# A change to a kernel

A Trainium2 kernel in raw Bass. Each change is traced through the code before it is run; then its result is given, and at the end why.

## The inputs

The reference program's inputs, by name, type and shape:

~~~text
L0_attn_x: float32 [16, 512, 256]
L0_attn_qkv_w: float32 [256, 768]
L0_attn_qkv_b: float32 [768]
L0_attn_rq_w: float32 [256, 64]
L0_attn_rq_b: float32 [64]
L0_attn_rkv_w: float32 [256, 128]
L0_attn_rkv_b: float32 [128]
L0_attn_rout_w: float32 [64, 256]
L0_attn_rout_b: float32 [256]
L0_attn_out_w: float32 [256, 256]
L0_attn_out_b: float32 [256]
L0_attn_gl_w: float32 [16, 1]
L0_attn_gr_w: float32 [16, 1]
L0_ffn_w_up: float32 [1024, 256]
L0_ffn_w_down: float32 [256, 1024]
~~~

## The kernel

This version passes the check below. Parts that the changes do not touch are left out, as marked.

~~~python
from contextlib import ExitStack
import concourse.bass as bass
from concourse import mybir
ALU = mybir.AluOpType
ACT = mybir.ActivationFunctionType
F32 = mybir.dt.float32
BF16 = mybir.dt.bfloat16
F16 = mybir.dt.float16
X = mybir.AxisListType.X
RADD = bass.bass_isa.ReduceOp.add
P = 128
NEG = -1.0e30
EPS = 1e-5
B, S, D = 16, 512, 256
H, HD = 16, 16
LH, LHD, LAT = 4, 16, 64
LD = LH * LHD
F = 1024
NB = S // P
KT = D // P
FT = F // P
CHUNK = S // LAT
SCALE = float(HD) ** -0.5
LSCALE = float(LHD) ** -0.5
VW = HD + 2
RW = D + H
PVW = 32
QPART = (0, 0, 0, 1, 1, 2)
KPART = (0, 1, 2, 0, 1, 0)
ROWS = HD * len(QPART)
EXC = ROWS
MAXR = ROWS + 1
KA, KB = ROWS + 1, ROWS + 3
GQ = 64
BAND = GQ + P
HG = H // 4
NU = HG * NB
NPT = 3
NM = NB * H // 2
NR = 3
TRAIL = 2
NP_VEC, NF_VEC = 6, 14
X_T, QK, LAT_IN, LAT_SCORES, VALUES, LAT_V, LAT_T, REMOTE = 0, 1, 5, 6, 8, 12, 13, 15
NSTEP_P = REMOTE + NB
GATE, MIX, MIX_T, OUT, NORM, XN_T, UP = 0, 1, 2, 3, 4, 5, 6
END = UP + FT
SECOND_HALF = (
# ... lines 48 to 53 left out
STEPS_P = [k for phase, k in SECOND_HALF if phase == "P"]
assert sorted(STEPS_P) == list(range(NSTEP_P))
assert [k for phase, k in SECOND_HALF if phase == "F"] == list(range(END + 1))
STAT_AT = 3
FIRST_HALF = NU + 2
P_RESULTS = {X_T: [0, 1], LAT_IN: [6, 7], LAT_V: [14, 15]}
# ... lines 60 to 62 left out
P_ORDER = [r for k in STEPS_P for r in P_RESULTS[k]]
P_PER = [len(P_ORDER[b::4]) for b in range(4)]
def order_of_work():
    order = []
# ... lines 67 to 75 left out
            order.append(("T", 1))
    return order + [("O", HG - 1)] + [("F", k) for k in range(15)]
WORK_ALL = order_of_work()
WORK_A = [x for x in WORK_ALL if x[0] in "AT"]
WORK_LAST = [x for x in WORK_ALL if x[0] in "OF"]
WORK_PER = [len(WORK_ALL[b::2]) for b in range(2)]
class Seq:
    def __init__(self, i, par, half):
        self.i, self.par, self.half = i, par, half
        self.known = isinstance(i, int)
        self.first = self.known and i == 0
        self.last = self.known and i == B - 1
        self.exists = not self.known or i < B
    def next(self):
        return Seq(self.i + 1, 1 - self.par, self.half + self.par)
    def before(self):
        return Seq(self.i - 1, 1 - self.par, self.half - (1 - self.par))
    def second_next(self):
        return Seq(self.i + 2, self.par, self.half + 1)
def count(s, per, k):
    return s.i * per + (k + 1)
def work_use(s, phase, k):
    if phase in "AT" and s.first:
        at = WORK_A.index((phase, k))
        return at % 2, at // 2
    at = (WORK_LAST if s.last and phase in "OF" else WORK_ALL).index((phase, k))
    slot = at % 2
    before = len(WORK_A[slot::2])
    if phase in "AT":
        before -= WORK_PER[slot]
    return slot, s.i * WORK_PER[slot] + (before + at // 2)
def p_use(s, result):
    at = P_ORDER.index(result)
    return at % 4, s.i * P_PER[at % 4] + at // 4
def score_use(s, u):
    return u % 2, s.i * (NU // 2) + u // 2
def over_sequences(eng, body):
    body(Seq(0, 0, 0))
    body(Seq(1, 1, 0))
    with eng.Fori(1, B // 2 - 1) as pair:
        body(Seq(pair * 2, 0, pair))
        body(Seq(pair * 2 + 1, 1, pair))
    body(Seq(B - 2, 0, B // 2 - 1))
    body(Seq(B - 1, 1, B // 2 - 1))
def build(nc, x, qkv_w, qkv_b, rq_w, rq_b, rkv_w, rkv_b, rout_w, rout_b, out_w, out_b, gl_w, gr_w,
          w_up, w_down, out):
    with ExitStack() as ctx:
        def sb(name, shape, dt=F32):
            return ctx.enter_context(nc.sbuf_tensor(name, shape, dt))
        def sem(name):
            return ctx.enter_context(nc.semaphore(name))
        ident = sb("ident", [P, P])
        identb = sb("identb", [P, P], BF16)
# ... lines 129 to 150 left out
        wup_t = sb("wup_t", [P, KT, F], F16)
        wdn_t = sb("wdn_t", [P, FT, D], F16)
        alpha = sb("alpha", [P, 8])
# ... lines 154 to 157 left out
        parts = sb("parts", [P, 3, 4, S], BF16)
        Qs = [sb(f"Qs{k}", [P, H, S], BF16) for k in range(2)]
        Ks = [sb(f"Ks{k}", [P, H, P + S], BF16) for k in range(2)]
        Vp = sb("Vp", [P, 2, NB, H * VW + PVW - VW])
# ... lines 162 to 172 left out
        gate = sb("gate", [P, 5, NB, H])
# ... lines 174 to 180 left out
        hbuf = sb("hbuf", [P, 2, S])
        hsq = sb("hsq", [P, 2, S])
# ... lines 183 to 190 left out
        work = ctx.enter_context(nc.psum_tensor("work", [P, 2, 512], F32))
        scores = ctx.enter_context(nc.psum_tensor("scores", [P, 2, 2, 512], F32))
        oacc = ctx.enter_context(nc.psum_tensor("oacc", [P, 2, 512], F32))
        parts_dram = nc.dram_tensor("parts_scratch", [3, 2 * D, S], BF16, kind="Internal").ap()
        nmax_dram = nc.dram_tensor("nmax_scratch", [2, H, S], BF16, kind="Internal").ap()
        passed = sem("passed")
        w_in = sem("w_in")
        consts = sem("consts")
        alpha_part = sem("alpha_part")
        alpha_all = sem("alpha_all")
        tern = sem("tern")
        tern_T = sem("tern_T")
        wt_done = sem("wt_done")
        prep_done = sem("prep_done")
        q_consts = sem("q_consts")
        pool_chain = sem("pool_chain")
# ... lines 207 to 249 left out
        y2_ready = sem("y2_ready")
        y2_vec = sem("y2_vec")
        ssq_mean = sem("ssq_mean")
        hroot = sem("hroot")
        y_ready = sem("y_ready")
        y_out = sem("y_out")
        block = ctx.enter_context(nc.Block())
        def p_bank(bank):
            return scores[:, bank // 2, bank % 2, :]
        def natural(stack, k):
            v = stack[:, :, :].rearrange("p h n -> p (h n)").bitcast(F32)
            if k == 0:
                return v[:, 0:FT * D]
            return v[:, FT * D:FT * D + KT * F]
        nat = [natural(Qs[0], k) for k in range(2)]
        ternary = [natural(Qs[1], k) for k in range(2)]
        below = parts[:, :, :, :].rearrange("p j t n -> p (j t n)").bitcast(F32)[:, 0:FT * D]
        def rows_of_all(v, n):
            return bass.AP(v.tensor, v.offset, [[0, P], [1, n]])
        loads = [
            (nat[0].rearrange("p (t d) -> p t d", t=FT), w_up.rearrange("(t p) d -> p t d", p=P)),
            (nat[1].rearrange("p (t f) -> p t f", t=KT), w_down.rearrange("(t p) f -> p t f", p=P)),
            (wqk[:, :, :], qkv_w[:, 0:2 * D].rearrange("(t p) n -> p t n", p=P)),
# ... lines 273 to 280 left out
            (brem[:, 0:D], rows_of_all(rout_b, D)),
            (bout[:, :], rows_of_all(out_b, D)),
            (glb[:, :], rows_of_all(gl_w, HD)),
            (grb[:, :], rows_of_all(gr_w, HD)),
        ] + [(wv[:, t, :, 0:HD], qkv_w[t * P:(t + 1) * P, 2 * D:3 * D].rearrange("p (h d) -> p h d", h=H))
             for t in range(KT)]
        W_ALL = 16 * len(loads)
        def wait_alone(eng, semaphore, value):
            eng.wait_ge(semaphore, value)
            eng.sem_inc(passed, 1)
        @block.sync
        def _(sp):
            xs = x.rearrange("s (b p) d -> s p b d", p=P)
            outs = out.rearrange("s (b p) d -> s p b d", p=P)
            def of_seq(t, i):
                return t[i] if isinstance(i, int) else t[bass.ds(i, 1)].squeeze(0)
            def load_x(s):
                if not s.first:
                    for t in range(KT):
                        bank, k = p_use(s.before(), t)
                        wait_alone(sp, p_full[bank], k + 1)
                sp.dma_start(xtok[:, :, :], of_seq(xs, s.i)).then_inc(x_in, 16)
            def load_xres(s):
                if not s.first:
                    for t in range(2):
                        slot, k = work_use(s.before(), "F", 2 + t)
                        wait_alone(sp, w_taken[slot], k + 1)
                sp.dma_start(xres[:, :, :], of_seq(xs, s.i)).then_inc(xres_in, 16)
            def restack(s):
                if not s.first:
                    wait_alone(sp, stacks_in[1 - s.par], (s.half + s.par) * (16 * 2 * len(QPART)))
                for j in range(3):
                    wait_alone(sp, (part0, part1, part2)[j], count(s, 4, 3))
                    sp.dma_start(parts_dram[j].rearrange("(t p) n -> p t n", p=P), parts[:, j, :, :]
                                 ).then_inc(parts_out, 16)
                if isinstance(s.i, int) and s.i < 2:
                    wait_alone(sp, q_consts, 1)
                else:
                    wait_alone(sp, pv_done, count(s, NU, -NU - 1))
                wait_alone(sp, parts_out, count(s, 1, 0) * 48)
                for r in range(len(QPART)):
                    rows = slice(HD * r, HD * r + HD)
                    sp.dma_start(Qs[s.par][rows, :, :],
                                 parts_dram[QPART[r], 0:D].rearrange("(h d) n -> d h n", d=HD)
                                 ).then_inc(stacks_in[s.par], 16)
                    sp.dma_start(Ks[s.par][rows, :, P:P + S],
                                 parts_dram[KPART[r], D:2 * D].rearrange("(h d) n -> d h n", d=HD)
                                 ).then_inc(stacks_in[s.par], 16)
            def move_max(s):
                for t in range(2):
                    slot, k = work_use(s, "T", t)
                    wait_alone(sp, w_taken[slot], k + 1)
                if not s.first:
                    wait_alone(sp, nmax_in[1 - s.par], (s.half + s.par) * 16)
                sp.dma_start(nmax_dram.rearrange("j h n -> h j n"), nmaxT[:, :, :]).then_inc(nmax_out, 16)
                wait_alone(sp, nmax_out, count(s, 1, 0) * 16)
                sp.dma_start(Qs[s.par][MAXR:MAXR + 2, :, :], nmax_dram).then_inc(nmax_in[s.par], 16)
            def store_before(s):
                wait_alone(sp, y_ready, count(s, NB, -1))
                sp.dma_start(of_seq(outs, s.i - 1), ytok[:, :, :]).then_inc(y_out, 16)
            def body(s):
                later = s.second_next()
                if later.exists:
                    load_x(later)
                load_xres(s)
                if not s.first:
                    store_before(s)
                if not s.last:
                    move_max(s.next())
                if later.exists:
                    restack(later)
            with nc.allow_non_contiguous_dma(reason="bias columns, a few hundred elements"):
                for dst, src in loads:
                    sp.dma_start(dst, src).then_inc(w_in, 16)
            load_x(Seq(0, 0, 0))
            load_x(Seq(1, 1, 0))
            restack(Seq(0, 0, 0))
            restack(Seq(1, 1, 0))
            move_max(Seq(0, 0, 0))
            over_sequences(sp, body)
            store_before(Seq(B, 0, B // 2))
            sp.wait_ge(y_out, 16 * B)
        @block.gpsimd
        def _(pool):
            links = [0]
            def link(ins):
                links[0] += 1
                ins.then_inc(pool_chain, 1)
                pool.wait_ge(pool_chain, links[0])
            pool.wait_ge(w_in, W_ALL)
            link(pool.memset(ones_col[:, :], 1.0))
            link(pool.memset(power[:, 0, :], -0.5))
            link(pool.memset(power[:, 1, :], 0.5))
            link(pool.memset(ident[:, :], 0.0))
            link(pool.memset(mask_edge[:, :, :], 0.0))
            link(pool.memset(mask_first[:, :], 0.0))
            link(pool.memset(lat_mask[:, :, :], 0.0))
            link(pool.memset(diag_mask[:, :, :], 1.0))
            link(pool.memset(dead[:, :, :], 0.0))
            link(pool.memset(live[:, :, :], 1.0))
            link(pool.memset(Vp[:, :, :, :], 0.0))
            link(pool.memset(wv[:, :, :, HD:VW], 0.0))
            link(pool.memset(bv[:, :, HD:VW], 1.0))
            for k in range(2):
                link(pool.memset(Ks[k][0:ROWS, :, 0:P], 0.0))
                link(pool.memset(Ks[k][ROWS:P, :, :], 1.0))
                link(pool.memset(Ks[k][EXC:EXC + 1, :, :], 0.0))
                link(pool.memset(Ks[k][EXC:EXC + 1, :, :].rearrange("p h (b c) -> p h b c", c=P)[:, :, :, 0:1],
                                 NEG))
            link(pool.affine_select(out=ident[:, :], in_=ident[:, :], compare_op=ALU.not_equal, fill=1.0,
                                    base=0, pattern=[[-1, P]], channel_multiplier=1))
            link(pool.tensor_copy(identb[:, :], ident[:, :]))
            for g in range(P // GQ):
                rows = slice(g * GQ, (g + 1) * GQ)
                link(pool.affine_select(out=mask_edge[rows, 0, :], in_=mask_edge[rows, 0, :],
                                        compare_op=ALU.is_ge, fill=NEG, base=0,
                                        pattern=[[1, GQ]], channel_multiplier=-1))
                link(pool.affine_select(out=mask_edge[rows, 1, :], in_=mask_edge[rows, 1, :],
# ... lines 399 to 414 left out
                                        pattern=[[-LHD, LH], [0, LAT]], channel_multiplier=1))
                link(pool.affine_select(out=diag_mask[rows, :, :], in_=diag_mask[rows, :, :],
                                        compare_op=ALU.is_ge, fill=0.0, base=LHD - 1,
                                        pattern=[[LHD, LH], [0, LAT]], channel_multiplier=-1))
            link(pool.memset(dead[0:1, 0, :], 1.0))
            pool.memset(live[0:CHUNK, 0, :], 0.0).then_inc(consts, 1)
            pool.wait_ge(alpha_part, 1)
            pool.partition_all_reduce(alpha[:, 4:6], alpha[:, 2:4], P, RADD).then_inc(alpha_all, 1)
            pool.wait_ge(wt_done, 2)
            for k in range(2):
                link(pool.memset(Qs[k][ROWS:P, :, :], 0.0))
                link(pool.memset(Qs[k][EXC:EXC + 1, :, :].rearrange("p h (b c) -> p h b c", c=P)[:, :, :, 0:1],
                                 1.0))
            pool.sem_inc(q_consts, 1)
            def p_step(s, k):
                if QK <= k < QK + 4:
                    t = k - QK
                    pool.wait_ge(part1, count(s, 4, t))
                    if t == 0 and not s.first:
                        pool.wait_ge(parts_out, count(s, 1, -1) * 48)
                    pool.tensor_tensor(parts[:, 2, t, :], qk_rest[:, t % 2, :], parts[:, 1, t, :],
                                       ALU.subtract).then_inc(part2, 1)
            def mask(s, u):
                pt = Pt[:, u % NPT, :, :]
# ... lines 439 to 442 left out
                if u % NB < NB - 1:
                    ins = pool.affine_select(out=pt[:, :, P:2 * P], in_=pt[:, :, P:2 * P],
                                             compare_op=ALU.is_ge, fill=0.0, base=0,
                                             pattern=[[0, 4], [-1, P]], channel_multiplier=1)
                ins.then_inc(masked, 1)
            def f_step(s, k):
                if k == GATE:
                    pool.wait_ge(gate_g, count(s, 1, 0))
                    for b in range(NB):
                        rv = rem[:, s.par, b, 0:D].rearrange("p (h d) -> p h d", h=H)
                        ins = pool.tensor_tensor(rv, rv, gate[:, 2, b, :].unsqueeze(2).to_broadcast([P, H, HD]),
                                                 ALU.mult)
                    ins.then_inc(rem_part, 1)
                if k == OUT:
                    pool.wait_ge(var_ready, count(s, 1, 0))
                    pool.tensor_tensor(rs[:, 0:2, :], rs[:, 3:5, :], power[:, :, :], ALU.pow
                                       ).then_inc(rstd_ready, 1)
                if UP <= k < END:
                    t = k - UP
                    pool.wait_ge(h_hi_ready, count(s, FT, t))
                    if t >= NR:
                        pool.wait_ge(down_done, count(s, FT, t - NR))
                    pool.tensor_tensor(h_lo[:, t % NR, :], hbuf[:, t % 2, :], h_hi[:, t % NR, :],
                                       ALU.subtract).then_inc(h_lo_ready, 1)
                if k == END:
                    pool.wait_ge(ssq_mean, count(s, 1, 0))
                    pool.tensor_tensor(rs[:, 2, :], rs[:, 3, :], power[:, 1, :], ALU.pow).then_inc(hroot, 1)
            def add_bias(s, b):
                if b == 0:
                    pool.wait_ge(xres_in, count(s, 1, 0) * 16)
                pool.tensor_tensor(xres[:, b, :], xres[:, b, :], bout[:, :], ALU.add).then_inc(xres_done, 1)
            def finish_before(s):
                pool.wait_ge(var2_ready, count(s, 1, -1))
                pool.tensor_tensor(rs[:, 0, :], rs[:, 3, :], power[:, 0, :], ALU.pow).then_inc(rstd2_ready, 1)
# ... lines 477 to 483 left out
                later = s.second_next()
                for phase, k in SECOND_HALF:
                    if phase == "F":
                        f_step(s, k)
                    elif later.exists:
                        p_step(later, k)
            for s in (Seq(0, 0, 0), Seq(1, 1, 0)):
                for k in STEPS_P:
                    p_step(s, k)
            over_sequences(pool, body)
            finish_before(Seq(B, 0, B // 2))
        @block.scalar
        def _(act):
            def p_step(s, k):
                if k == X_T:
                    for t in range(KT):
                        bank, n = p_use(s, t)
                        act.wait_ge(p_full[bank], n + 1)
                        if not s.first:
                            for b in range(NB):
                                last, m = p_use(s.before(), 10 + b)
                                act.wait_ge(p_full[last], m + 1)
                        nc.scalar.activation(xT[:, t, :], p_bank(bank), ACT.Copy).then_inc(p_taken[bank], 1)
                if QK <= k < QK + 4:
                    t = k - QK
                    bank, n = p_use(s, 2 + t)
                    act.wait_ge(p_full[bank], n + 1)
                    if t == 0 and not s.first:
                        act.wait_ge(parts_out, count(s, 1, -1) * 48)
                    nc.scalar.activation(parts[:, 0, t, :], p_bank(bank), ACT.Identity,
                                         bias=bqk[:, t:t + 1]).then_inc(part0, 1)
                if QK < k <= QK + 4:
                    t = k - QK - 1
                    bank, n = p_use(s, 2 + t)
                    act.wait_ge(p_taken[bank], n + 1)
                    nc.scalar.activation(parts[:, 1, t, :], qk_rest[:, t % 2, :], ACT.Copy).then_inc(part1, 1)
                if LAT_SCORES <= k < LAT_SCORES + 2:
                    b2 = k - LAT_SCORES
                    bank, n = p_use(s, 8 + b2)
                    act.wait_ge(p_taken[bank], n + 1)
                    lp = lat_p[:, 2 * b2:2 * b2 + 2, :, :].rearrange("p b h l -> p (b h l)")
                    nc.scalar.activation(lp, lp, ACT.Exp, scale=LSCALE).then_inc(lat_exp, 1)
                if k == LAT_V:
                    for t in range(2):
                        bank, n = p_use(s, 14 + t)
                        act.wait_ge(p_full[bank], n + 1)
                        nc.scalar.activation(rvr[:, t, :], p_bank(bank)[:, 0:RW], ACT.Copy
                                             ).then_inc(p_taken[bank], 1)
                if LAT_T <= k < LAT_T + 2:
                    t = k - LAT_T
                    bank, n = p_use(s, 16 + t)
                    act.wait_ge(p_full[bank], n + 1)
                    nc.scalar.activation(lat_pT[:, 2 * t:2 * t + 2, :, :].rearrange("p b t n -> p (b t n)"),
                                         p_bank(bank), ACT.Copy).then_inc(p_taken[bank], 1)
            def max_high(s, t):
                slot, k = work_use(s, "T", t)
                act.wait_ge(w_full[slot], k + 1)
                if t == 0 and not s.first:
                    act.wait_ge(nmax_out, count(s, 1, -1) * 16)
                nc.scalar.activation(nmaxT[:, 0, 2 * P * t:2 * P * (t + 1)], work[0:H, slot, 0:2 * P],
                                     ACT.Copy).then_inc(nmax_hi, 1)
            def copy_o(s, hg):
                act.wait_ge(pv_done, count(s, NU, NB * hg + NB - 1))
                if hg > 0:
                    slot, k = work_use(s, "O", hg - 1)
                    act.wait_ge(w_full[slot], k + 1)
                nc.scalar.activation(oT[:, :], oacc[:, hg % 2, :], ACT.Copy).then_inc(oT_ready, 1)
# ... lines 551 to 562 left out
            def f_step(s, k):
                if k == GATE:
                    act.wait_ge(gate_z, count(s, 1, 0))
                    nc.scalar.activation(gate[:, 1, :, :], gate[:, 0, :, :], ACT.Exp, scale=-1.0
                                         ).then_inc(gate_e, 1)
                if k == MIX_T:
                    for t in range(KT):
                        slot, n = work_use(s, "F", t)
                        act.wait_ge(w_full[slot], n + 1)
                        nc.scalar.activation(mixT[:, t, :], work[:, slot, :], ACT.Copy
                                             ).then_inc(w_taken[slot], 1)
                if k == NORM:
                    for b in range(NB):
                        act.wait_ge(x1_ready, count(s, NB, b))
                        nc.scalar.activation(xn[:, b, :], x1[:, b, :], ACT.Copy, scale=rs[:, 2, b:b + 1]
                                             ).then_inc(xn_ready, 1)
                if k == XN_T:
                    for t in range(KT):
                        slot, n = work_use(s, "F", 4 + t)
                        act.wait_ge(w_full[slot], n + 1)
                        nc.scalar.activation(xnT[:, 0, t, :], work[:, slot, :], ACT.Copy).then_inc(xn_hi, 1)
                if UP <= k < END:
                    t = k - UP
                    slot, n = work_use(s, "F", 6 + t)
                    act.wait_ge(w_full[slot], n + 1)
                    if t >= 2:
                        act.wait_ge(h_lo_ready, count(s, FT, t - 2))
                        act.wait_ge(h_sq, count(s, FT, t - 2))
                    nc.scalar.activation(hbuf[:, t % 2, :], work[:, slot, :], ACT.Gelu
                                         ).then_inc(w_taken[slot], 1)
                    act.wait_ge(w_taken[slot], n + 1)
                    if t >= 3:
                        act.wait_ge(h_added, count(s, FT - 1, t - 3))
                    nc.scalar.activation(h_sum[:, :] if t == 0 else hsq[:, t % 2, :], hbuf[:, t % 2, :],
                                         ACT.Square).then_inc(h_sq, 1)
            def body(s):
# ... lines 599 to 609 left out
                for phase, k in SECOND_HALF:
                    if phase == "F":
                        f_step(s, k)
                    elif later.exists:
                        p_step(later, k)
            act.wait_ge(w_in, W_ALL)
            for s in (Seq(0, 0, 0), Seq(1, 1, 0)):
                for k in STEPS_P:
                    p_step(s, k)
            for t in range(2):
                max_high(Seq(0, 0, 0), t)
            over_sequences(act, body)
        @block.vector
        def _(dve):
            links = [0]
            def link(ins):
                links[0] += 1
                ins.then_inc(vec_chain, 1)
                dve.wait_ge(vec_chain, links[0])
            dve.wait_ge(w_in, W_ALL)
            sums = gate[:, 0:2, :, :].rearrange("p k b h -> p k (b h)")
            for k in range(2):
                link(nc.vector.tensor_reduce(sums[:, k, :], nat[k].rearrange("p (a n) -> p a n", a=NB * H), X,
                                             ALU.add, apply_absolute_value=True))
            nc.vector.tensor_reduce(alpha[:, 2:4], sums, X, ALU.add).then_inc(alpha_part, 1)
            dve.wait_ge(alpha_all, 1)
            nc.vector.tensor_scalar(alpha[:, 0:2], alpha[:, 4:6], 0.5 / (F * D), None, ALU.mult)
            link(nc.vector.tensor_scalar(alpha[:, 6:8], alpha[:, 4:6], -0.5 / (F * D), None, ALU.mult))
            for k in range(2):
                link(nc.vector.tensor_scalar(below, nat[k], alpha[:, 6 + k:7 + k], None, ALU.is_lt))
                nc.vector.scalar_tensor_tensor(out=ternary[k], in0=nat[k], scalar=alpha[:, k:k + 1],
                                               in1=below, op0=ALU.is_gt, op1=ALU.subtract).then_inc(tern, 1)
                dve.wait_ge(tern, k + 1)
            dve.wait_ge(consts, 1)
            tmp = ytok[:, 0, :].rearrange("p (h d) -> p h d", h=H)
            gl3 = glb[:, :].unsqueeze(1).to_broadcast([P, H, HD])
            gr3 = grb[:, :].unsqueeze(1).to_broadcast([P, H, HD])
            rem3 = brem[:, 0:D].rearrange("p (h d) -> p h d", h=H)
            wro3 = wro[LD:2 * LD, 0:D].rearrange("p (h d) -> p h d", h=H)
            for w3, o in [(wv[:, t, :, 0:HD], wv[:, t, :, HD + 1:VW]) for t in range(KT)] + \
                         [(bv[:, :, 0:HD], bv[:, :, HD + 1:VW])]:
                link(nc.vector.tensor_tensor(tmp, w3, gl3, ALU.mult))
                link(nc.vector.tensor_reduce(o, tmp, X, ALU.add))
            link(nc.vector.tensor_tensor(tmp, rem3, gr3, ALU.mult))
            link(nc.vector.tensor_reduce(brem[:, D:RW], tmp, X, ALU.add))
            link(nc.vector.tensor_tensor(tmp[LD:2 * LD], wro3, gr3[LD:2 * LD], ALU.mult))
            nc.vector.tensor_reduce(wro[LD:2 * LD, D:RW], tmp[LD:2 * LD], X, ALU.add).then_inc(prep_done, 1)
            for k in range(2):
                dve.wait_ge(tern_T, k + 1)
                for a in range(2):
                    for b in range(2):
                        if k == 0:
                            ins = nc.vector.tensor_copy(wup_t[:, a, 512 * b:512 * b + 512], scores[:, a, b, :])
                        else:
                            ins = nc.vector.tensor_copy(wdn_t[:, 4 * b:4 * b + 4, a * P:(a + 1) * P],
                                                        scores[:, a, b, :].rearrange("p (t n) -> p t n", n=P))
                ins.then_inc(wt_done, 1)
            p_links = [0]
            f_links = [0]
            def p_mark(ins):
                p_links[0] += 1
                ins.then_inc(p_vec, 1)
            def p_done(s, ins):
                p_mark(ins)
                dve.wait_ge(p_vec, count(s, NP_VEC, p_links[0] - 1))
            def p_step(s, k):
                def take(u):
                    bank, n = p_use(s, u)
                    dve.wait_ge(p_full[bank], n + 1)
                    return bank, n
# ... lines 680 to 688 left out
                if QK <= k < QK + 4:
# ... lines 690 to 694 left out
                    nc.vector.scalar_tensor_tensor(out=qk_rest[:, t % 2, :], in0=p_bank(bank),
                                                   scalar=bqk[:, t:t + 1], in1=parts[:, 0, t, :],
                                                   op0=ALU.add, op1=ALU.subtract).then_inc(p_taken[bank], 1)
                if k == LAT_IN:
                    bank, n = take(6)
# ... lines 700 to 763 left out
                def mark(ins):
                    f_links[0] += 1
                    ins.then_inc(f_vec, 1)
                def sync():
                    dve.wait_ge(f_vec, count(s, NF_VEC, f_links[0] - 1))
                def done(ins):
                    mark(ins)
                    sync()
                def take(u):
                    slot, n = work_use(s, "F", u)
                    dve.wait_ge(w_full[slot], n + 1)
                    return slot, n
# ... lines 776 to 866 left out
            def finish_before(s, u):
                if u == 0:
                    dve.wait_ge(y2_ready, count(s, 1, -1))
                if u < NB:
                    nc.vector.bn_stats(stats[:, u, :], ytok[:, u, :]).then_inc(y2_vec, 1)
                if u == NB:
                    wait_alone(dve, y2_vec, count(s, NB + 1, -2))
                    for b in range(NB):
                        ins = nc.vector.bn_aggr(mv[:, b, :], stats[:, b, :])
                    ins.then_inc(y2_vec, 1)
                    dve.wait_ge(y2_vec, count(s, NB + 1, -1))
                    nc.vector.tensor_scalar(rs[:, 3, :], mv[:, :, 1], EPS, None, ALU.add).then_inc(var2_ready, 1)
                if NB + 2 <= u < 2 * NB + 2:
                    b = u - NB - 2
                    if b == 0:
                        dve.wait_ge(rstd2_ready, count(s, 1, -1))
                    nc.vector.tensor_scalar(ytok[:, b, :], ytok[:, b, :], mv[:, b, 0:1], rs[:, 0, b:b + 1],
                                            ALU.subtract, ALU.mult).then_inc(y_ready, 1)
            def body(s):
                for u in range(FIRST_HALF):
# ... lines 887 to 897 left out
                later = s.second_next()
                for phase, k in SECOND_HALF:
                    if phase == "F":
                        f_step(s, k)
                    elif later.exists:
                        p_step(later, k)
            for s in (Seq(0, 0, 0), Seq(1, 1, 0)):
                for k in STEPS_P:
                    p_step(s, k)
            for phase, k in WORK_A:
                (maxima if phase == "A" else max_low)(Seq(0, 0, 0), k)
            over_sequences(dve, body)
            for u in range(2 * NB + 2):
                finish_before(Seq(B, 0, B // 2), u)
        @block.tensor
        def _(pe):
            pe.wait_ge(w_in, W_ALL)
            pe.wait_ge(consts, 1)
            for k in range(2):
                pe.wait_ge(tern, k + 1)
                if k:
                    pe.wait_ge(wt_done, 1)
                for a in range(2):
                    for b in range(2):
                        for c in range(4):
                            t = 4 * b + c
                            src = ternary[0][:, t * D + a * P:t * D + (a + 1) * P] if k == 0 else \
                                ternary[1][:, a * F + t * P:a * F + (t + 1) * P]
                            mm = nc.tensor.transpose(scores[:, a, b, c * P:(c + 1) * P], src, ident[:, :])
                mm.then_inc(tern_T, 1)
            pe.wait_ge(wt_done, 2)
            pe.wait_ge(prep_done, 1)
            def work_bank(s, phase, u):
                slot, k = work_use(s, phase, u)
                if not (isinstance(k, int) and k == 0):
                    pe.wait_ge(w_taken[slot], k)
                return slot
            def bank_p(s, u):
# ... lines 936 to 940 left out
                return bank
            def product(out, lhs, rhs, n=KT):
                for t in range(n):
                    mm = nc.tensor.matmul(out, lhs(t), rhs(t), start=(t == 0), stop=(t == n - 1))
                return mm
            def p_taken_by(s, *us):
                for u in us:
                    bank, n = p_use(s, u)
                    pe.wait_ge(p_taken[bank], n + 1)
            def p_step(s, k):
                if k == X_T:
                    pe.wait_ge(x_in, count(s, 1, 0) * 16)
                    for t in range(KT):
                        bank = bank_p(s, t)
                        for b in range(NB):
                            mm = nc.tensor.transpose(p_bank(bank)[:, b * P:(b + 1) * P],
                                                     xtok[:, b, t * P:(t + 1) * P], ident[:, :])
                        mm.then_inc(p_full[bank], 1)
                if k == QK:
                    p_taken_by(s, 0, 1)
# ... lines 961 to 1094 left out
            def f_step(s, k):
# ... lines 1096 to 1135 left out
                if k == END:
                    for f in range(FT - TRAIL, FT):
                        if f == FT - 1:
                            pe.wait_ge(h_added, count(s, FT - 1, FT - 2))
                            slot = work_bank(s, "F", 14)
                            for b in range(NB):
                                mm = nc.tensor.matmul(work[:, slot, b:b + 1], h_sum[:, b * P:(b + 1) * P],
                                                      ones_col[:, :], start=True, stop=True)
                            mm.then_inc(w_full[slot], 1)
                        down(s, f)
            def body(s):
# ... lines 1147 to 1162 left out
                later = s.second_next()
                for phase, k in SECOND_HALF:
                    if phase == "F":
                        f_step(s, k)
                    elif later.exists:
                        p_step(later, k)
            for s in (Seq(0, 0, 0), Seq(1, 1, 0)):
                for k in STEPS_P:
                    p_step(s, k)
            for phase, k in WORK_A:
                (max_scores if phase == "A" else maxima_T)(Seq(0, 0, 0), k)
            over_sequences(pe, body)
INPUTS = ["L0_attn_x", "L0_attn_qkv_w", "L0_attn_qkv_b", "L0_attn_rq_w", "L0_attn_rq_b", "L0_attn_rkv_w",
          "L0_attn_rkv_b", "L0_attn_rout_w", "L0_attn_rout_b", "L0_attn_out_w", "L0_attn_out_b",
          "L0_attn_gl_w", "L0_attn_gr_w", "L0_ffn_w_up", "L0_ffn_w_down"]
def kernel(**inputs):
    import numpy as np
    import concourse.bacc as bacc
    from concourse.bass_utils import run_bass_kernel_spmd
    nc = bacc.Bacc("TRN2", target_bir_lowering=False, num_devices=1)
    arrays, args = {}, []
    for name in INPUTS:
        a = np.ascontiguousarray(inputs[name])
        arrays[name] = a
        args.append(nc.dram_tensor(name, a.shape, mybir.dt.from_np(a.dtype), kind="ExternalInput").ap())
    out = nc.dram_tensor("y", (B, S, D), F32, kind="ExternalOutput").ap()
    build(nc, *args, out)
    r = run_bass_kernel_spmd(nc, [arrays], core_ids=[0])
    return r.results[0]["y"]
~~~

## The check

Each version is built for the chip and then run in the instruction-level simulator with its race detector on. The run must end, and the outputs must be finite and agree with the reference within bounds. A version can fail by a data race, a semaphore race, a deadlock, NaN or inf, wrong values, a read of memory that it has not written, or a refusal by the build. The simulator fills memory that was never written with NaN and refuses most reads of bytes that still belong to an earlier tile.

## Change 1, to the kernel above

~~~diff
--- before.py
+++ after.py
@@ -1,4 +1,5 @@
 from contextlib import ExitStack
+import numpy as np
 import concourse.bass as bass
 from concourse import mybir
 ALU = mybir.AluOpType
@@ -79,6 +80,20 @@
 WORK_A = [x for x in WORK_ALL if x[0] in "AT"]
 WORK_LAST = [x for x in WORK_ALL if x[0] in "OF"]
 WORK_PER = [len(WORK_ALL[b::2]) for b in range(2)]
+def order_of_prologue():
+    order = []
+    for k in STEPS_P:
+        order.append(("P0", k))
+        order += [("W", j) for j, after in enumerate(TERNARY_AFTER) if after == k]
+    order += [("W", 2), ("W", 3)]
+    rest = list(WORK_A)
+    for n, k in enumerate(STEPS_P):
+        order.append(("P1", k))
+        if n >= 4:
+            order, rest = order + rest[:3], rest[3:]
+    return order + rest
+TERNARY_AFTER = (QK + 3, VALUES + 3)
+PROLOGUE = order_of_prologue()
 class Seq:
     def __init__(self, i, par, half):
         self.i, self.par, self.half = i, par, half
@@ -195,6 +210,8 @@
         nmax_dram = nc.dram_tensor("nmax_scratch", [2, H, S], BF16, kind="Internal").ap()
         passed = sem("passed")
         w_in = sem("w_in")
+        ff_in = sem("ff_in")
+        ones_set = sem("ones_set")
         consts = sem("consts")
         alpha_part = sem("alpha_part")
         alpha_all = sem("alpha_all")
@@ -253,17 +270,17 @@
         hroot = sem("hroot")
         y_ready = sem("y_ready")
         y_out = sem("y_out")
+        START = {"P0": Seq(0, 0, 0), "P1": Seq(1, 1, 0)}
         block = ctx.enter_context(nc.Block())
         def p_bank(bank):
             return scores[:, bank // 2, bank % 2, :]
-        def natural(stack, k):
-            v = stack[:, :, :].rearrange("p h n -> p (h n)").bitcast(F32)
-            if k == 0:
-                return v[:, 0:FT * D]
-            return v[:, FT * D:FT * D + KT * F]
-        nat = [natural(Qs[0], k) for k in range(2)]
-        ternary = [natural(Qs[1], k) for k in range(2)]
-        below = parts[:, :, :, :].rearrange("p j t n -> p (j t n)").bitcast(F32)[:, 0:FT * D]
+        nat_all = Qs[1][:, :, :].rearrange("p h n -> p (h n)").bitcast(F32)
+        nat = nat_all[:, 0:FT * D], nat_all[:, FT * D:FT * D + KT * F]
+        ternary = [t[:, :, :].rearrange("p k n -> p (k n)").bitcast(BF16) for t in (hbuf, hsq)]
+        below = Vp[:, 1, :, :].rearrange("p b n -> p (b n)").bitcast(BF16)[:, 0:FT * D]
+        def in_pairs(stack):
+            return stack[:, :, :].bitcast(F32)
+        ONE_PAIR = float(np.array([0x3F803F80], np.uint32).view(np.float32)[0])
         def rows_of_all(v, n):
             return bass.AP(v.tensor, v.offset, [[0, P], [1, n]])
         loads = [
@@ -284,7 +301,8 @@
             (grb[:, :], rows_of_all(gr_w, HD)),
         ] + [(wv[:, t, :, 0:HD], qkv_w[t * P:(t + 1) * P, 2 * D:3 * D].rearrange("p (h d) -> p h d", h=H))
              for t in range(KT)]
-        W_ALL = 16 * len(loads)
+        ff_loads, loads = loads[:2], loads[2:]
+        W_ALL, W_FF = 16 * len(loads), 16 * len(ff_loads)
         def wait_alone(eng, semaphore, value):
             eng.wait_ge(semaphore, value)
             eng.sem_inc(passed, 1)
@@ -313,8 +331,8 @@
                     wait_alone(sp, (part0, part1, part2)[j], count(s, 4, 3))
                     sp.dma_start(parts_dram[j].rearrange("(t p) n -> p t n", p=P), parts[:, j, :, :]
                                  ).then_inc(parts_out, 16)
-                if isinstance(s.i, int) and s.i < 2:
-                    wait_alone(sp, q_consts, 1)
+                if s.known and s.i < 2:
+                    wait_alone(sp, q_consts, s.i + 1)
                 else:
                     wait_alone(sp, pv_done, count(s, NU, -NU - 1))
                 wait_alone(sp, parts_out, count(s, 1, 0) * 48)
@@ -350,9 +368,11 @@
                 if later.exists:
                     restack(later)
             with nc.allow_non_contiguous_dma(reason="bias columns, a few hundred elements"):
+                load_x(Seq(0, 0, 0))
                 for dst, src in loads:
                     sp.dma_start(dst, src).then_inc(w_in, 16)
-            load_x(Seq(0, 0, 0))
+                for dst, src in ff_loads:
+                    sp.dma_start(dst, src).then_inc(ff_in, 16)
             load_x(Seq(1, 1, 0))
             restack(Seq(0, 0, 0))
             restack(Seq(1, 1, 0))
@@ -367,29 +387,22 @@
                 links[0] += 1
                 ins.then_inc(pool_chain, 1)
                 pool.wait_ge(pool_chain, links[0])
-            pool.wait_ge(w_in, W_ALL)
+            link(pool.memset(ident[:, :], 0.0))
+            link(pool.affine_select(out=ident[:, :], in_=ident[:, :], compare_op=ALU.not_equal, fill=1.0,
+                                    base=0, pattern=[[-1, P]], channel_multiplier=1))
+            link(pool.tensor_copy(identb[:, :], ident[:, :]))
+            pool.sem_inc(consts, 1)
             link(pool.memset(ones_col[:, :], 1.0))
             link(pool.memset(power[:, 0, :], -0.5))
             link(pool.memset(power[:, 1, :], 0.5))
-            link(pool.memset(ident[:, :], 0.0))
             link(pool.memset(mask_edge[:, :, :], 0.0))
             link(pool.memset(mask_first[:, :], 0.0))
             link(pool.memset(lat_mask[:, :, :], 0.0))
             link(pool.memset(diag_mask[:, :, :], 1.0))
             link(pool.memset(dead[:, :, :], 0.0))
             link(pool.memset(live[:, :, :], 1.0))
-            link(pool.memset(Vp[:, :, :, :], 0.0))
             link(pool.memset(wv[:, :, :, HD:VW], 0.0))
             link(pool.memset(bv[:, :, HD:VW], 1.0))
-            for k in range(2):
-                link(pool.memset(Ks[k][0:ROWS, :, 0:P], 0.0))
-                link(pool.memset(Ks[k][ROWS:P, :, :], 1.0))
-                link(pool.memset(Ks[k][EXC:EXC + 1, :, :], 0.0))
-                link(pool.memset(Ks[k][EXC:EXC + 1, :, :].rearrange("p h (b c) -> p h b c", c=P)[:, :, :, 0:1],
-                                 NEG))
-            link(pool.affine_select(out=ident[:, :], in_=ident[:, :], compare_op=ALU.not_equal, fill=1.0,
-                                    base=0, pattern=[[-1, P]], channel_multiplier=1))
-            link(pool.tensor_copy(identb[:, :], ident[:, :]))
             for g in range(P // GQ):
                 rows = slice(g * GQ, (g + 1) * GQ)
                 link(pool.affine_select(out=mask_edge[rows, 0, :], in_=mask_edge[rows, 0, :],
@@ -418,13 +431,16 @@
                                         pattern=[[LHD, LH], [0, LAT]], channel_multiplier=-1))
             link(pool.memset(dead[0:1, 0, :], 1.0))
             pool.memset(live[0:CHUNK, 0, :], 0.0).then_inc(consts, 1)
-            pool.wait_ge(alpha_part, 1)
-            pool.partition_all_reduce(alpha[:, 4:6], alpha[:, 2:4], P, RADD).then_inc(alpha_all, 1)
-            pool.wait_ge(wt_done, 2)
-            for k in range(2):
-                link(pool.memset(Qs[k][ROWS:P, :, :], 0.0))
+            def exclude_k(k):
+                link(pool.memset(in_pairs(Ks[k])[EXC:EXC + 1], 0.0))
+                link(pool.memset(Ks[k][EXC:EXC + 1, :, :].rearrange("p h (b c) -> p h b c", c=P)[:, :, :, 0:1],
+                                 NEG))
+            def exclude_q(k):
                 link(pool.memset(Qs[k][EXC:EXC + 1, :, :].rearrange("p h (b c) -> p h b c", c=P)[:, :, :, 0:1],
                                  1.0))
+            pool.wait_ge(ones_set, 1)
+            exclude_k(0)
+            exclude_q(0)
             pool.sem_inc(q_consts, 1)
             def p_step(s, k):
                 if QK <= k < QK + 4:
@@ -467,6 +483,19 @@
                 if k == END:
                     pool.wait_ge(ssq_mean, count(s, 1, 0))
                     pool.tensor_tensor(rs[:, 2, :], rs[:, 3, :], power[:, 1, :], ALU.pow).then_inc(hroot, 1)
+            def w_step(j):
+                if j == 0:
+                    pool.wait_ge(alpha_part, 1)
+                    pool.partition_all_reduce(alpha[:, 4:6], alpha[:, 2:4], P, RADD).then_inc(alpha_all, 1)
+                    pool.wait_ge(alpha_all, 1)
+                if j == 1:
+                    pool.wait_ge(ones_set, 2)
+                    exclude_k(1)
+                    pool.wait_ge(tern, 2)
+                    link(pool.memset(Vp[:, :, :, H * VW:], 0.0))
+                    link(pool.memset(in_pairs(Qs[1])[ROWS:P], 0.0))
+                    exclude_q(1)
+                    pool.sem_inc(q_consts, 1)
             def add_bias(s, b):
                 if b == 0:
                     pool.wait_ge(xres_in, count(s, 1, 0) * 16)
@@ -487,9 +516,11 @@
                         f_step(s, k)
                     elif later.exists:
                         p_step(later, k)
-            for s in (Seq(0, 0, 0), Seq(1, 1, 0)):
-                for k in STEPS_P:
-                    p_step(s, k)
+            for phase, k in PROLOGUE:
+                if phase == "W":
+                    w_step(k)
+                elif phase in ("P0", "P1"):
+                    p_step(START[phase], k)
             over_sequences(pool, body)
             finish_before(Seq(B, 0, B // 2))
         @block.scalar
@@ -613,11 +644,11 @@
                     elif later.exists:
                         p_step(later, k)
             act.wait_ge(w_in, W_ALL)
-            for s in (Seq(0, 0, 0), Seq(1, 1, 0)):
-                for k in STEPS_P:
-                    p_step(s, k)
-            for t in range(2):
-                max_high(Seq(0, 0, 0), t)
+            for phase, k in PROLOGUE:
+                if phase == "T":
+                    max_high(Seq(0, 0, 0), k)
+                elif phase in ("P0", "P1"):
+                    p_step(START[phase], k)
             over_sequences(act, body)
         @block.vector
         def _(dve):
@@ -626,21 +657,12 @@
                 links[0] += 1
                 ins.then_inc(vec_chain, 1)
                 dve.wait_ge(vec_chain, links[0])
+            nc.vector.memset(in_pairs(Qs[0])[ROWS:P], 0.0)
+            for k in range(2):
+                nc.vector.memset(in_pairs(Ks[k])[0:ROWS, :, 0:P // 2], 0.0)
+                nc.vector.memset(in_pairs(Ks[k])[ROWS:P], ONE_PAIR).then_inc(ones_set, 1)
             dve.wait_ge(w_in, W_ALL)
-            sums = gate[:, 0:2, :, :].rearrange("p k b h -> p k (b h)")
-            for k in range(2):
-                link(nc.vector.tensor_reduce(sums[:, k, :], nat[k].rearrange("p (a n) -> p a n", a=NB * H), X,
-                                             ALU.add, apply_absolute_value=True))
-            nc.vector.tensor_reduce(alpha[:, 2:4], sums, X, ALU.add).then_inc(alpha_part, 1)
-            dve.wait_ge(alpha_all, 1)
-            nc.vector.tensor_scalar(alpha[:, 0:2], alpha[:, 4:6], 0.5 / (F * D), None, ALU.mult)
-            link(nc.vector.tensor_scalar(alpha[:, 6:8], alpha[:, 4:6], -0.5 / (F * D), None, ALU.mult))
-            for k in range(2):
-                link(nc.vector.tensor_scalar(below, nat[k], alpha[:, 6 + k:7 + k], None, ALU.is_lt))
-                nc.vector.scalar_tensor_tensor(out=ternary[k], in0=nat[k], scalar=alpha[:, k:k + 1],
-                                               in1=below, op0=ALU.is_gt, op1=ALU.subtract).then_inc(tern, 1)
-                dve.wait_ge(tern, k + 1)
-            dve.wait_ge(consts, 1)
+            dve.wait_ge(consts, 2)
             tmp = ytok[:, 0, :].rearrange("p (h d) -> p h d", h=H)
             gl3 = glb[:, :].unsqueeze(1).to_broadcast([P, H, HD])
             gr3 = grb[:, :].unsqueeze(1).to_broadcast([P, H, HD])
@@ -654,16 +676,37 @@
             link(nc.vector.tensor_reduce(brem[:, D:RW], tmp, X, ALU.add))
             link(nc.vector.tensor_tensor(tmp[LD:2 * LD], wro3, gr3[LD:2 * LD], ALU.mult))
             nc.vector.tensor_reduce(wro[LD:2 * LD, D:RW], tmp[LD:2 * LD], X, ALU.add).then_inc(prep_done, 1)
-            for k in range(2):
-                dve.wait_ge(tern_T, k + 1)
-                for a in range(2):
-                    for b in range(2):
-                        if k == 0:
-                            ins = nc.vector.tensor_copy(wup_t[:, a, 512 * b:512 * b + 512], scores[:, a, b, :])
-                        else:
-                            ins = nc.vector.tensor_copy(wdn_t[:, 4 * b:4 * b + 4, a * P:(a + 1) * P],
-                                                        scores[:, a, b, :].rearrange("p (t n) -> p t n", n=P))
-                ins.then_inc(wt_done, 1)
+            def w_step(j):
+                if j == 0:
+                    dve.wait_ge(ff_in, W_FF)
+                    sums = gate[:, 0:2, :, :].rearrange("p k b h -> p k (b h)")
+                    for k in range(2):
+                        link(nc.vector.tensor_reduce(sums[:, k, :],
+                                                     nat[k].rearrange("p (a n) -> p a n", a=NB * H), X,
+                                                     ALU.add, apply_absolute_value=True))
+                    nc.vector.tensor_reduce(alpha[:, 2:4], sums, X, ALU.add).then_inc(alpha_part, 1)
+                if j == 1:
+                    dve.wait_ge(alpha_all, 1)
+                    nc.vector.tensor_scalar(alpha[:, 0:2], alpha[:, 4:6], 0.5 / (F * D), None, ALU.mult)
+                    link(nc.vector.tensor_scalar(alpha[:, 6:8], alpha[:, 4:6], -0.5 / (F * D), None, ALU.mult))
+                    for k in range(2):
+                        link(nc.vector.tensor_scalar(below, nat[k], alpha[:, 6 + k:7 + k], None, ALU.is_lt))
+                        nc.vector.scalar_tensor_tensor(out=ternary[k], in0=nat[k], scalar=alpha[:, k:k + 1],
+                                                       in1=below, op0=ALU.is_gt, op1=ALU.subtract
+                                                       ).then_inc(tern, 1)
+                        dve.wait_ge(tern, k + 1)
+                if j >= 2:
+                    dve.wait_ge(tern_T, j - 1)
+                    for a in range(2):
+                        for b in range(2):
+                            if j == 2:
+                                ins = nc.vector.tensor_copy(wup_t[:, a, 512 * b:512 * b + 512],
+                                                            (work, oacc)[a][:, b, :])
+                            else:
+                                ins = nc.vector.tensor_copy(
+                                    wdn_t[:, 4 * b:4 * b + 4, a * P:(a + 1) * P],
+                                    (work, oacc)[a][:, b, :].rearrange("p (t n) -> p t n", n=P))
+                    ins.then_inc(wt_done, 1)
             p_links = [0]
             f_links = [0]
             def p_mark(ins):
@@ -901,32 +944,33 @@
                         f_step(s, k)
                     elif later.exists:
                         p_step(later, k)
-            for s in (Seq(0, 0, 0), Seq(1, 1, 0)):
-                for k in STEPS_P:
-                    p_step(s, k)
-            for phase, k in WORK_A:
-                (maxima if phase == "A" else max_low)(Seq(0, 0, 0), k)
+            for phase, k in PROLOGUE:
+                if phase == "W":
+                    w_step(k)
+                elif phase in ("P0", "P1"):
+                    p_step(START[phase], k)
+                else:
+                    (maxima if phase == "A" else max_low)(Seq(0, 0, 0), k)
             over_sequences(dve, body)
             for u in range(2 * NB + 2):
                 finish_before(Seq(B, 0, B // 2), u)
         @block.tensor
         def _(pe):
-            pe.wait_ge(w_in, W_ALL)
-            pe.wait_ge(consts, 1)
-            for k in range(2):
-                pe.wait_ge(tern, k + 1)
-                if k:
-                    pe.wait_ge(wt_done, 1)
-                for a in range(2):
-                    for b in range(2):
-                        for c in range(4):
-                            t = 4 * b + c
-                            src = ternary[0][:, t * D + a * P:t * D + (a + 1) * P] if k == 0 else \
-                                ternary[1][:, a * F + t * P:a * F + (t + 1) * P]
-                            mm = nc.tensor.transpose(scores[:, a, b, c * P:(c + 1) * P], src, ident[:, :])
-                mm.then_inc(tern_T, 1)
-            pe.wait_ge(wt_done, 2)
-            pe.wait_ge(prep_done, 1)
+            def w_step(j):
+                if j >= 2:
+                    k = j - 2
+                    pe.wait_ge(tern, k + 1)
+                    if k:
+                        pe.wait_ge(wt_done, 1)
+                    for a in range(2):
+                        for b in range(2):
+                            for c in range(4):
+                                t = 4 * b + c
+                                src = ternary[0][:, t * D + a * P:t * D + (a + 1) * P] if k == 0 else \
+                                    ternary[1][:, a * F + t * P:a * F + (t + 1) * P]
+                                mm = nc.tensor.matmul((work, oacc)[a][:, b, c * P:(c + 1) * P], src,
+                                                      identb[:, :], start=True, stop=True)
+                    mm.then_inc(tern_T, 1)
             def work_bank(s, phase, u):
                 slot, k = work_use(s, phase, u)
                 if not (isinstance(k, int) and k == 0):
@@ -1166,17 +1210,27 @@
                         f_step(s, k)
                     elif later.exists:
                         p_step(later, k)
-            for s in (Seq(0, 0, 0), Seq(1, 1, 0)):
-                for k in STEPS_P:
-                    p_step(s, k)
-            for phase, k in WORK_A:
-                (max_scores if phase == "A" else maxima_T)(Seq(0, 0, 0), k)
+            for phase, k in PROLOGUE:
+                if phase == "W":
+                    w_step(k)
+                elif phase in ("P0", "P1"):
+                    if (phase, k) == ("P0", X_T):
+                        pe.wait_ge(consts, 1)
+                    if (phase, k) == ("P0", QK):
+                        pe.wait_ge(w_in, W_ALL)
+                        pe.wait_ge(consts, 2)
+                    if (phase, k) == ("P0", VALUES):
+                        pe.wait_ge(prep_done, 1)
+                    p_step(START[phase], k)
+                else:
+                    if (phase, k) == ("A", 0):
+                        pe.wait_ge(wt_done, 2)
+                    (max_scores if phase == "A" else maxima_T)(Seq(0, 0, 0), k)
             over_sequences(pe, body)
 INPUTS = ["L0_attn_x", "L0_attn_qkv_w", "L0_attn_qkv_b", "L0_attn_rq_w", "L0_attn_rq_b", "L0_attn_rkv_w",
           "L0_attn_rkv_b", "L0_attn_rout_w", "L0_attn_rout_b", "L0_attn_out_w", "L0_attn_out_b",
           "L0_attn_gl_w", "L0_attn_gr_w", "L0_ffn_w_up", "L0_ffn_w_down"]
 def kernel(**inputs):
-    import numpy as np
     import concourse.bacc as bacc
     from concourse.bass_utils import run_bass_kernel_spmd
     nc = bacc.Bacc("TRN2", target_bir_lowering=False, num_devices=1)
~~~

### Trace

**Step 1. The hunks in order.**
- `numpy` import moves to the top; `order_of_prologue`, `TERNARY_AFTER = (4, 11)` and `PROLOGUE` are new.
- New semaphores `ff_in`, `ones_set`; new dict `START`.
- `nat` moves to `Qs[1]`; `ternary` to `hbuf`/`hsq` as bf16; `below` to `Vp[:, 1]` as bf16; `in_pairs` and `ONE_PAIR` are new.
- The two feed-forward loads get `ff_in`; `load_x(0)` goes first; `q_consts` is waited for at `s.i + 1`.
- Pool: no `w_in` wait, `ident` first, `consts` incremented twice, Ks/Qs fills split, `w_step(0)` and `w_step(1)`.
- Scalar, vector and tensor follow `PROLOGUE`. Vector fills Ks and `Qs[0]`. The ternary transposes become bf16 matmuls into `work` and `oacc`. PE waits move.

**Step 2. Sizes of the new views.** `Qs[1]` holds 16·512 bf16 = 4096 F32 per partition; `nat` takes 2048 + 2048. `hbuf` and `hsq` hold 1024 F32 = 2048 bf16 each; `ternary[0]` needs 8·256 = 2048 and `ternary[1]` needs 2·1024 = 2048. `Vp[:, 1]` holds 4·302 = 1208 F32 = 2416 bf16, and `below` takes 2048. All fit. No tensor is added.

**Step 3. Number formats.** `below` is 0 or 1 and `ternary` is -1, 0 or 1, exact in bf16. `0x3F803F80` is two bf16 ones, and `float()` of a float32 is exact. The Ks memset over `0:P // 2` pairs covers bf16 columns 0..127. Row starts 0 and 96 with 32 rows are the areas filled before. The tensor product `src.T @ identb` gives the same transpose into F32 PSUM, with both operands bf16.

**Step 4. `consts`.** Pool links `ident` and `identb`, so each has completed before `pool.sem_inc(consts, 1)`. The second increment rides on the last `live` memset, all predecessors linked. PE waits for 1 before `("P0", X_T)`, which needs only `ident`, and for 2 at QK. Vector waits for 2 before it writes `wv[..., HD+1:VW]`. Both increments come from pool in order, so a wait for 1 means the first and a wait for 2 means both.

**Step 5. Pool lost its `w_in` wait: who reads loaded bytes there?** `add_bias` reads `bout`. Before any body, pool ran `pool.wait_ge(part1, ...)`; `part1` comes from Scalar, which starts with `act.wait_ge(w_in, W_ALL)`. That orders it. Can the `wv` memset collide with its load? The load writes `wv[:, t, :, 0:HD]`, the memset `HD:VW`; F32 columns 0..15 and 16..17 share no byte. The load of `bv` is in left-out lines and is not judged.

**Step 6. Ks and `Qs[0]`.** Vector issues `Qs[0][ROWS:P]`, then Ks[0] twice, the last with `ones_set` to 1; then Ks[1] to 2. The Trainium skill's PSUM page calls the Vector queue strict FIFO, and the memsets share no bytes; the increment on the later memset carries the earlier one. Pool waits for 1, writes row 96 of Ks[0] and `Qs[0]`, linked, and sets `q_consts` to 1. `restack(0)` waits for 1, then its DMA writes rows 0..95 only. Row 97..98 of `Qs[0]` is written by `move_max`, later on SP. PE's view of Ks comes after these DMAs; its wait lies in left-out code.

**Step 7. `Qs[1]` and Ks[1].** The loads land under `ff_in` = 32 and Vector waits for `W_FF` = 2·16 = 32. Last read of `nat[1]`: the instruction that raises `tern` to 2. Pool's `w_step(1)` waits `ones_set` 2 and `tern` 2, then clears `Qs[1][96:128]`, sets row 96, and raises `q_consts` to 2. `restack(1)` waits `wait_alone(sp, q_consts, s.i + 1)` = 2, so no DMA overwrites `nat` early.

**Step 8. Does Vp miss its full memset?** The removed memset cleared all 302 columns. The new one clears 288..301 of both parities, after `tern` 2, so `below` is no longer live. Columns 0..287 depend on the VALUES step, partly left out; `wv` and `bv` are filled across all 18 columns per head, 16·18 = 288. For parity 1 the step runs in P1, after W1 on the same Vector queue. For parity 0, `Vp[:, 0]` is written in P0 on bytes W1 does not touch. PE's first PV product follows `masked`, which pool raises only after `w_step(1)`; that PE wait is unprinted.

**Step 9. PSUM.** W2 writes both banks of `work` and `oacc`, then `tern_T` = 1. Vector copies and raises `wt_done` to 1; PE waits for it before W3. P0 and P1 use `scores` banks only, and Scalar's copies there meet no W access. Who keeps `("A", 0)` off `work`? `pe.wait_ge(wt_done, 2)`. `oacc` is first used after it too. Four `start=True` products share a bank with disjoint columns; the bits clear but data stays, and nothing accumulates.

**Step 10. `hbuf`, `hsq` afterwards.** Scalar's Gelu writes `hbuf` in the first body after `w_full`, raised by a PE product issued after W3, and matmuls complete in program order. Closed.

**Step 11. Can the new order lock?**
- SP: `load_x(0)`, loads, ff loads, `load_x(1)` (needs P0 X_T), `restack(0)` (part0..2 = 4, `q_consts` 1).
- Vector: memsets, prep, P0 to QK+3, W0 (needs `ff_in`), further P0 steps, W1 (needs `alpha_all` 1).
- Pool reaches its W0 at the same place in `PROLOGUE`, waits `alpha_part` 1, reduces, then waits its own `alpha_all`. It reaches W1 and waits `tern` 2, which Vector's W1 gives without pool.
- PE: W2 waits `tern` 1, W3 `wt_done` 1.
- P1 QK on Scalar waits `parts_out` 48, supplied by `restack(0)` before SP needs anything of P1.
- After the fifth P1 step, up to three A/T items follow each step; their scores need Seq 0's stacks, filled by `restack(0)`. `restack(1)` wants `stacks_in[0]` = 12·16 = 192, also its result, and part counts of 8.
- `move_max(0)` comes last; no printed P1, A or T line waits for it. No cycle appears.

**Step 12. Moved waits.** PE lost `prep_done` at the start; it returns before `("P0", VALUES)`. `wro` and `wv` are first needed in VALUES or later if `STEPS_P` keeps numeric order, whose lines are left out. `wup_t` and `wdn_t` are ready by `wt_done` 2. `gate[:, 0:2]` now serves as scratch after P0 QK+3 on Vector; its printed cross-engine readers are in `f_step`.

**Step 13. Weighing.** No printed line gives a fault. The riskiest new access is `nat` in `Qs[1]` under later stacks, closed by `wait_alone(sp, q_consts, s.i + 1)` with pool's `tern` 2; next is `work` reused by A, closed by `pe.wait_ge(wt_done, 2)`. What remains is A/T interleaved with P1 in left-out helpers, where a shared scratch would show as a race. A pass is the forecast.

Verdict before the run: it passes the check (chance of passing: 83 in 100).

### Result

The version passed the check.

## Why change 1 passed

A near version failed with a data race:

~~~text
RaceCondition: Serialization hazard (Pool instruction with Q7 core 6 writing SBUF partitions 96-111 then Pool instruction with Q7 core 0 writing SBUF partitions 96-111): the earlier instruction is Pool instruction #44 and engine Pool is only synchronized with Pool instructions through #40 when the current instruction issues; two Q7 cores both reading, or both writing, the same 16 SBUF partitions at the same time can corrupt data and hang the Pool engine (seen on trn2 hardware). Make the Pool engine wait for the earlier instruction's completion before it issues the current one.
Earlier instruction:
[cut]
~~~

From that version to this one (the hunks that bear on the fault; 6 others are left out):

~~~diff
--- before.py
+++ after.py
@@ -484,4 +488,5 @@
                     pool.wait_ge(alpha_part, 1)
                     pool.partition_all_reduce(alpha[:, 4:6], alpha[:, 2:4], P, RADD).then_inc(alpha_all, 1)
+                    pool.wait_ge(alpha_all, 1)
                 if j == 1:
                     pool.wait_ge(ones_set, 2)
~~~

The place most easily broken is the first memset of `exclude_k(1)` in Pool's `w_step(1)`. Its operand starts at partition `EXC` = 96, so Q7 core 0 works on 96-111. The four P0 subtractions on `parts[:, 2, t, :]` and the `partition_all_reduce` start at partition 0, so there core 6 has 96-111. None of the five goes through `link`. The rule is the message's: two Q7 cores must not both read, or both write, the same 16 partitions at once, and Pool must wait for the earlier instruction's completion. The Trainium skill's GPSIMD page agrees that consecutive Pool instructions are no barrier between cores.

The line that holds is `pool.wait_ge(alpha_all, 1)` after the reduction. The reduction completes only when all eight cores are done, and each core has by then finished its share of the subtractions. The near version lacks the line: its waits on `alpha_part` and `ones_set` cannot show that the reduction is complete, because Vector raises both without it, no printed line makes them cover the last subtraction, and `pool.wait_ge(tern, 2)` comes after `exclude_k(1)`. Its message says Pool was synchronized only through #40. The earlier access, #44, is likely the last subtraction or the reduction, since the cut text does not name it.

In the original kernel, `pool.wait_ge(wt_done, 2)` stood before the row-96 Qs memsets, and Vector's chain to it passes `dve.wait_ge(alpha_all, 1)`.

The trace in hindsight. The forecast was right, but no step examined the Q7 core maps, so the riskiest pair stayed unclosed. Step 11 met the deciding wait, "then waits its own `alpha_all`", only as a possible lock. Step 7 followed `Qs[1]` and passed over the `exclude_k(1)` that stands before the `tern` wait.

Step 11 is false in "which Vector's W1 gives without pool": Vector's W1 first needs `dve.wait_ge(alpha_all, 1)`, raised by Pool's W0; only Pool's W1 is not needed.

Steps 5, 6, 8, 12 and 13 leaned on left-out lines for the `bv` load, PE's wait on the stacks, the VALUES writes, the step order and the A/T helpers. The pass settles these doubts for the checker's run; on a chip they are not run.

To carry over. When Pool work is moved or a wait dropped, check each Pool compute instruction whose operand starts at another partition than its unlinked predecessors: if both read, or both write, the same 16 partitions through different Q7 cores, a wait that covers the earlier completion, or an explicit drain, must stand between them.
